# A change to a kernel

A Trainium2 kernel in raw Bass. Each change is traced through the code before it is run; then its result is given, and at the end why.

## The inputs

From the reference program:

~~~python
kernel_name = 'mk_gnn_resnorm_d4_gnn_r32_1eed57'
~~~

The reference program's inputs, by name, type and shape:

~~~text
x: float32 [50000, 128]
src: int32 [100000]
dst: int32 [100000]
L0_gnn_W1: float32 [128, 256]
L0_gnn_b1: float32 [256]
L0_gnn_W2: float32 [256, 128]
L0_gnn_b2: float32 [128]
L1_gnn_ws0: float32 [128, 256]
L1_gnn_wn0: float32 [128, 256]
L1_gnn_b0: float32 [256]
L1_gnn_ws1: float32 [256, 256]
L1_gnn_wn1: float32 [256, 256]
L1_gnn_b1: float32 [256]
L1_gnn_ws2: float32 [256, 128]
L1_gnn_wn2: float32 [256, 128]
L1_gnn_b2: float32 [128]
L2_gnn_W_msg: float32 [128, 128]
L2_gnn_b_msg: float32 [128]
L2_gnn_W_att: float32 [256, 1]
L2_gnn_b_att: float32 [1]
L2_gnn_W_ih: float32 [384, 128]
L2_gnn_b_ih: float32 [384]
L2_gnn_W_hh: float32 [384, 128]
L2_gnn_b_hh: float32 [384]
L2_gnn_gamma: float32 [128]
L2_gnn_beta: float32 [128]
L3_gnn_W_neigh: float32 [128, 128]
L3_gnn_b_neigh: float32 [128]
L3_gnn_W_self: float32 [128, 128]
L3_gnn_b_self: float32 [128]
~~~

## The kernel

This version passes the check below. Parts that the changes do not touch are left out, as marked.

~~~python
import math
from contextlib import ExitStack
import concourse.bass as bass
from concourse import mybir
F32 = mybir.dt.float32
F32R = mybir.dt.float32r
BF16 = mybir.dt.bfloat16
I32 = mybir.dt.int32
U32 = mybir.dt.uint32
ALU = mybir.AluOpType
ACT = mybir.ActivationFunctionType
AX_X = mybir.AxisListType.X
P = 128
# ... lines 14 to 18 left out
GRP = BLK * P
T = -(-NODES // GRP)
# ... lines 21 to 43 left out
MW = D + 4
# ... lines 45 to 69 left out
def is_first(t, slots=2):
    return isinstance(t, int) and t < slots
def wait_for(eng, sem, value):
    eng.wait_ge(sem, value)
    if not isinstance(value, int):
        eng.sem_inc(PASSED[0], 1)
PASSED = []
class Turn:
    def __init__(self, j, unroll, d):
# ... lines 79 to 81 left out
        self.n = self.use(2)
        self.r = d % 4
        self.e = d % 8
        self.m = self.use(4)
    def use(self, slots):
        if self.j is None:
            return self.d // slots
        return self.j * (self.unroll // slots) + self.d // slots
def over_groups(eng, stages, unroll=8):
    lim = T - 2
    def step(s):
        for lag, stage in stages:
            if 0 <= s - lag < T:
                stage(Turn(None, unroll, s - lag))
    most = max(lag for lag, _ in stages)
    head = max(2 + most, unroll)
    head += (T - 2 - head) % unroll
    for s in range(head):
        step(s)
    with eng.Fori(0, (lim - head) // unroll) as j:
        for o in range(unroll):
            for lag, stage in stages:
                stage(Turn(j, unroll, head + o - lag))
    for s in range(lim, T + most):
        step(s)
def col(tile, i, n=1):
    return tile[:, bass.ds(i, n)]
def group_of(table, t, b=BLK):
    v = table.rearrange("(t p b) f -> t p (b f)", p=P, b=b)
    return v[bass.ds(t, 1)].rearrange("o p f -> (o p) f")
def slab_of(table, t):
    return table[bass.ds(t, 1)].rearrange("o p f -> (o p) f")
def build_program(nc, x, src, dst, w1, b1, w2, b2, ws0, wn0, sb0, ws1, wn1, sb1, ws2, wn2, sb2,
                  w_msg, b_msg, w_att, b_att, w_ihT, b_ih, w_hhT, b_hh, gamma, beta,
                  w_nT, b_n, w_sT, b_s, out):
    top = ExitStack()
    def sb(name, shape, dt=F32):
        return top.enter_context(nc.sbuf_tensor(name, shape, dt))
    def dram(name, shape, dt=F32):
        return nc.dram_tensor(name, shape, dt, kind="Internal").ap()
    PASSED[:] = [top.enter_context(nc.semaphore("waits_passed"))]
    t_x0 = dram("t_x0", (2 * NPAD, D))
    t_h0 = dram("t_h0", (2 * NPAD, D))
    t_x1 = dram("t_x1", (2 * NPAD, D))
    t_h = dram("t_h", (2 * NPAD, HID))
    t_v = dram("t_v", (2 * NPAD, D))
    t_m = dram("t_m", (2 * NPAD, MW))
    t_x3 = dram("t_x3", (2 * NPAD, D))
    r1 = dram("r1", (NPAD, D))
# ... lines 131 to 136 stand in the diff
    dinv_d = dram("dinv_d", (T, GRP))
    inv_d = dram("inv_d", (T, GRP))
    idx = sb("idx", [P, SLOTS], U32)
    dcol = sb("dcol", [P, SLOTS])
    dsg = sb("dsg", [P, SLOTS])
    dinv_n = sb("dinv_n", [P, T * BLK])
    dinv2_n = sb("dinv2_n", [P, T * BLK])
    inv_n = sb("inv_n", [P, T * BLK])
    selfinv_n = sb("selfinv_n", [P, T * BLK])
    iota = sb("iota", [P, GRP])
    ident = sb("ident", [P, P])
    own = sb("own", [P, 1])
    general = sb("general", [P, 1], I32)
    own1 = sb("own1", [P, 1])
    id_own1 = sb("id_own1", [P, P])
    id_own = sb("id_own", [P, P])
    bn_acc = sb("bn_acc", [P, T + BLK - 1, 6])
    bn_mv = sb("bn_mv", [P, 2])
    bn_a = sb("bn_a", [P, 1])
    bn_c = sb("bn_c", [P, 1])
    w1_s = sb("w1_s", [P, HID])
    w2_s = sb("w2_s", [P, 2, D])
    b1_c = sb("b1_c", [P, 2])
    b2_r = sb("b2_r", [P, BLK, D])
# ... lines 161 to 170 left out
    wih_s = sb("wih_s", [P, 3 * D])
    whh_s = sb("whh_s", [P, 3 * D])
    bih_c = sb("bih_c", [P, 3])
    bhh_c = sb("bhh_c", [P, 3])
# ... lines 175 to 181 left out
    bank = [top.enter_context(nc.psum_tensor(f"bank{i}", [P, 512], F32)) for i in range(8)]
    class Phase:
# ... lines 184 to 191 left out
        def pair(self, name, shape, dt=F32, n=2):
            return [self.tile(f"{name}{u}", shape, dt) for u in range(n)]
        def sem(self, name):
            self.own_sems.append(nc.alloc_semaphore(f"{self.name}_{name}"))
            return self.own_sems[-1]
        def sems(self, name, n=2):
            return [self.sem(f"{name}{u}") for u in range(n)]
    def weight_loads():
# ... lines 200 to 203 left out
        loads = [
# ... lines 205 to 212 left out
            (wih_s[:, :], w_ihT), (whh_s[:, :], w_hhT), (wn_s[:, :], w_nT), (wsx_s[:, :], w_sT),
            (b1_c[:, :], column(b1, 2)), (sb1_c[:, :], column(sb1, 2)),
            (bih_c[:, :], column(b_ih, 3)), (bhh_c[:, :], column(b_hh, 3)),
# ... lines 216 to 224 left out
    def sort_edges():
        with ExitStack() as ctx:
# ... lines 227 to 252 left out
            sums = value[:, :, :, :].rearrange("p c o f -> p (c o f)")[:, 0:4 * 512]\
# ... lines 254 to 259 left out
            picked, moved, held, judged, judgement = (sem("picked"), sem("moved"), sem("held"), sem("judged"),
# ... lines 261 to 336 left out
            def _(act):
                act.wait_ge(turned, 1)
                act.activation(s_t[:, LEAD:LEAD + 512], bank[0][:, :], ACT.Copy).then_inc(kept, 1)
                act.activation(s_t[:, LEAD + 512:CW], bank[1][:, 0:CW - LEAD - 512], ACT.Copy).then_inc(kept, 1)
                act.wait_ge(moved, -(-EC // PACK))
                for n in (1, 3):
                    act.activation(sums[:, n, :, :].rearrange("p s f -> p (s f)"), bank[4 + n][:, :], ACT.Copy)\
                       .then_inc(held, 1)
            @block.vector
            def _(dve):
# ... lines 347 to 462 left out
                for n in (0, 2):
                    last = dve.tensor_copy(sums[:, n, :, :].rearrange("p s f -> p (s f)"), bank[4 + n][:, :])
                then(last)
                dve.wait_ge(held, 2)
                v = sums[:, :, :, :].rearrange("p n s f -> p (n s) f")[:, 0:SLOTS, :]
# ... lines 468 to 496 left out
    class EdgeRows:
        def __init__(self, ph, table, width, split=False):
# ... lines 499 to 507 left out
            self.gathered = ph.sems("rows_gathered", 2 * SG)
# ... lines 509 to 511 left out
        def batch(self, q):
            a, b = BATCH[q.r]
            if isinstance(q.t, int) and q.t >= T // SG * SG:
# ... lines 515 to 534 left out
        def fetch(self, pool):
            over_groups(pool, [(0, lambda q: self.gather(pool, q))])
        def arrived(self, eng, q):
            a, b = BATCH[q.r]
            c, d = self.batch(q)
            eng.wait_ge(self.gathered[q.e], q.use(8) * (16 * (b - a)) + 16 * (d - c))
# ... lines 541 to 543 left out
        def take_hi(self, act, q):
# ... lines 545 to 547 left out
            act.activation(self.hi[:, a:b, :], self.rows[:, a:b, :], ACT.Copy).then_inc(self.split, 1)
# ... lines 549 to 564 left out
        def on_vector(self, dve, stages, ahead=None):
            ahead = ahead or (3 if self.halves else 4)
            over_groups(dve, [(0, lambda q: self.aim(dve, q))] +
# ... lines 568 to 571 left out
        def sum_by_feature(self, pe, q, banks, close=True):
            todo = pieces(q.r, not (isinstance(q.t, int) and q.t >= T // SG * SG))
# ... lines 574 to 582 left out
    class LayerNorm:
# ... lines 584 to 607 left out
        def root(self, act, q):
            act.wait_ge(self.varied, q.t + 1)
            act.activation(self.std[q.u][:, :], self.var[q.u][:, :], ACT.Sqrt).then_inc(self.rooted, 1)
# ... lines 611 to 625 left out
    def load(sp, q, to, what, loaded, free=None, slots=2):
        if free is not None and not (isinstance(q.t, int) and q.t < slots):
            wait_for(sp, free, q.t - (slots - 1))
        sp.dma_start(to, what).then_inc(loaded, 16)
    def store(sp, q, to, what, made, stored):
        wait_for(sp, made, q.t + 1)
        sp.dma_start(to, what).then_inc(stored[q.d % len(stored)], 16)
    def all_stored(sp, *stored):
        for sems in stored:
            for u, sem in enumerate(sems):
                sp.wait_ge(sem, 16 * ((T + len(sems) - 1 - u) // len(sems)))
# ... lines 637 to 675 left out
    def general_sums(table, width, kind="rows"):
        JUNK = NPAD + P
        sums = sums_by_width[width]
        with ExitStack() as ctx:
            ph = Phase(ctx, f"sums{len(summed_for)}")
# ... lines 681 to 702 left out
            def _(sp):
# ... lines 704 to 709 left out
                view = sums[0:NPAD, :].rearrange("(t p b) f -> t p (b f)", p=P, b=BLK)
# ... lines 711 to 713 left out
                sp.dma_start(sums[NPAD:NPAD + P, 0:width], zero[:, 0:width]).then_inc(copied, 16)
                sp.dma_start(sums[JUNK:JUNK + P, 0:width], zero[:, 0:width]).then_inc(copied, 16)
# ... lines 716 to 720 left out
                if kind == "ones":
                    for k in range(BLK):
                        sp.dma_start(degs[:, :, k], sums[0:NPAD, :].rearrange("(t p b) f -> p t b f", p=P, b=BLK)
# ... lines 724 to 729 left out
                else:
                    sp.wait_ge(copied, 16 * moves)
                    sp.dma_start(table[0:NPAD, :], sums[0:NPAD, 0:width]).then_inc(copied, 16)
                    sp.wait_ge(copied, 16 * (moves + 1))
            @block.gpsimd
            def _(pool):
# ... lines 736 to 745 left out
                with pool.Fori(0, EC) as c:
# ... lines 747 to 758 left out
                    pool.indirect_dma_start(
                        out=sums, out_offset=bass.IndirectOffsetOnAxis(ap=to_now[:, :], axis=0),
# ... lines 761 to 881 left out
    def scale_degrees():
        with ExitStack() as ctx:
# ... lines 884 to 887 left out
            root = ph.tile("root", [T, GRP])
# ... lines 889 to 892 left out
            def _(sp):
                sp.dma_start(deg[:, :], deg_d).then_inc(got, 16)
                sp.wait_ge(made, 2)
                sp.dma_start(dinv_d, root[:, :]).then_inc(kept, 16)
# ... lines 897 to 899 left out
            def _(act):
                act.wait_ge(rooted, 1)
                act.activation(root[:, :], a[:, :], ACT.Sqrt).then_inc(rooted, 1)
            @block.tensor
            def _(pe):
                pe.wait_ge(made, 2)
                for i, tile in enumerate((root, b)):
# ... lines 907 to 911 left out
            def _(dve):
# ... lines 913 to 924 left out
                then(dve.reciprocal(root[:, :], root[:, :]))
# ... lines 926 to 934 left out
    def scale_x():
        with ExitStack() as ctx:
            ph = Phase(ctx, "sx")
            xin, xout = ph.pair("in", [P, GRP], n=4), ph.pair("out", [P, GRP], n=4)
            loaded, scaled, stored = ph.sems("loaded", 4), ph.sem("scaled"), ph.sems("stored", 4)
            block = ctx.enter_context(nc.Block())
            @block.sync
            def _(sp):
                over_groups(sp, [(0, lambda q: load_x(sp, q, xin, loaded, scaled)),
                                 (3, lambda q: store(sp, q, group_of(t_x0[0:NPAD, :], q.t), xout[q.r][:, :],
                                                     scaled, stored))])
                all_stored(sp, stored)
            @block.scalar
            def _(act):
                def scale(q):
# ... lines 950 to 952 left out
                    for b in range(BLK):
                        last = act.activation(xout[q.r][:, b * D:(b + 1) * D], xin[q.r][:, b * D:(b + 1) * D],
                                              ACT.Copy, scale=col(dinv_n, q.t * BLK + b))
                    last.then_inc(scaled, 1)
                over_groups(act, [(0, scale)])
    def load_x(sp, q, to, loaded, free):
        if isinstance(q.t, int) and q.t == T - 1:
            load(sp, q, to[q.d % len(to)][0:LASTP, :],
                 x[(T - 1) * GRP:NODES, :].rearrange("(p b) f -> p (b f)", b=BLK),
                 loaded[q.d % len(to)], free, len(to))
        else:
            load(sp, q, to[q.d % len(to)][:, :], group_of(x[0:(T - 1) * GRP, :], q.t),
                 loaded[q.d % len(to)], free, len(to))
    def gcn_first():
        with ExitStack() as ctx:
# ... lines 968 to 971 left out
            agg = ph.pair("agg", [P, GRP])
            hid = ph.pair("hid", [P, 2, GRP])
            hout, rout = ph.pair("hout", [P, GRP]), ph.pair("rout", [P, GRP])
            loaded, loaded_x, loaded_s = ph.sems("loaded"), ph.sems("loaded_x"), ph.sems("loaded_s")
            agged, relued, scaled, rested = ph.sem("agged"), ph.sem("relued"), ph.sem("scaled"), ph.sem("rested")
            hidden, lowered, link = ph.sem("hidden"), ph.sem("lowered"), ph.sem("link")
            st_h, st_r = ph.sems("stored_h"), ph.sems("stored_r")
# ... lines 979 to 983 left out
            def _(sp):
                over_groups(sp, [
                    (0, lambda q: load(sp, q, own_rows[q.u][:, :], own_group(t_x0, q.t), loaded[q.u], e.summed)),
                    (1, lambda q: load(sp, q, scale_row[q.u][:, :], row_of(dinv_d, q.t), loaded_s[q.u], agged)),
                    (6, lambda q: load_x(sp, q, xin, loaded_x, rested)),
                    (7, lambda q: store(sp, q, group_of(t_h0[0:NPAD, :], q.t), hout[q.u][:, :], scaled, st_h)),
                    (8, lambda q: store(sp, q, group_of(r1, q.t), rout[q.u][:, :], rested, st_r))])
                all_stored(sp, st_h, st_r)
            @block.tensor
            def _(pe):
                def sums(q):
# ... lines 995 to 1004 left out
                def up(q):
# ... lines 1006 to 1008 left out
                    for h in range(2):
                        last = pe.matmul(bank[2 + 4 * q.u + h][:, :], w1_s[:, h * P:(h + 1) * P], agg[q.u][:, :],
                                         start=True, stop=True)
                    last.then_inc(hidden, 1)
# ... lines 1013 to 1022 left out
                over_groups(pe, [(1, sums), (5, down), (3, up)])
            @block.scalar
            def _(act):
                def relu(q):
                    act.wait_ge(hidden, q.t + 1)
# ... lines 1028 to 1033 left out
                def scale(q):
                    act.wait_ge(lowered, q.t + 1)
                    if not is_first(q.t):
                        act.wait_ge(st_h[q.u], q.n * 16)
                        act.wait_ge(rested, q.t - 1)
                    for b in range(BLK):
                        last = act.activation(hout[q.u][:, b * D:(b + 1) * D],
                                              bank[4 + q.u][:, b * D:(b + 1) * D], ACT.Copy,
                                              scale=col(dinv_n, q.t * BLK + b))
                    last.then_inc(scaled, 1)
                over_groups(act, [(4, relu), (6, scale), (0, lambda q: e.take_hi(act, q))])
            @block.vector
            def _(dve):
                def scale_sums(q):
                    dve.wait_ge(e.summed, q.t + 1)
                    dve.wait_ge(loaded_s[q.u], q.n * 16 + 16)
                    if not is_first(q.t):
                        dve.wait_ge(hidden, q.t - 1)
                    dve.tensor_tensor(planes(agg[q.u]), nodes(bank[q.u]), planes(scale_row[q.u]), ALU.mult)\
                       .then_inc(agged, 1)
                def rest(q):
# ... lines 1055 to 1058 left out
                    for b in range(BLK):
                        f = slice(b * D, (b + 1) * D)
# ... lines 1061 to 1069 left out
    def gcn_second():
        with ExitStack() as ctx:
            ph = Phase(ctx, "g2")
            e = EdgeRows(ph, t_h0, D)
            agg = ph.pair("agg", [P, GRP])
            ln = LayerNorm(ph)
            rest, z, xout = ph.pair("rest", [P, GRP], n=4), ph.pair("z", [P, GRP], n=4), ph.pair("xout", [P, GRP])
            held, turned = ph.sem("held"), ph.sem("turned")
            loaded, added, stored = ph.sems("loaded", 4), ph.sem("added"), ph.sems("stored")
# ... lines 1079 to 1084 left out
            def _(sp):
                over_groups(sp, [
                    (3, lambda q: load(sp, q, rest[q.r][:, :], group_of(r1, q.t), loaded[q.r], added, 4)),
                    (9, lambda q: store(sp, q, group_of(t_x1[0:NPAD, :], q.t), xout[q.u][:, :], ln.applied,
                                        stored))])
                all_stored(sp, stored)
            @block.tensor
            def _(pe):
                def sums(q):
                    e.fetched(pe, q)
                    if not is_first(q.t):
                        pe.wait_ge(held, q.t - 1)
                    e.sum_by_feature(pe, q, [bank[q.u]]).then_inc(e.summed, 1)
                def turn(q):
                    pe.wait_ge(held, q.t + 1)
                    if not is_first(q.t):
                        pe.wait_ge(weighted, q.t - 1)
                    for b in range(BLK):
                        last = pe.transpose(bank[2 + q.u][:, b * P:(b + 1) * P],
                                            agg[q.u][:, b * P:(b + 1) * P], ident[:, :])
                    last.then_inc(turned, 1)
                over_groups(pe, [(3, turn), (1, sums)])
            @block.scalar
            def _(act):
                def hold(q):
# ... lines 1110 to 1112 left out
                    act.activation(planes(agg[q.u]), nodes(bank[q.u]), ACT.Copy).then_inc(held, 1)
                def weight(q):
# ... lines 1115 to 1117 left out
                    for b in range(BLK):
                        last = act.activation(scaled[q.u][:, b * D:(b + 1) * D],
                                              bank[2 + q.u][:, b * D:(b + 1) * D], ACT.Copy,
                                              scale=col(dinv_n, q.t * BLK + b))
                    last.then_inc(weighted, 1)
                def apply(q):
                    if not is_first(q.t):
                        act.wait_ge(stored[q.u], q.n * 16)
                    ln.normalise(act, q, xout[q.u], z[q.r])
                over_groups(act, [(2, hold), (4, weight), (6, lambda q: ln.root(act, q)), (8, apply)])
            @block.vector
            def _(dve):
                def add(q):
                    dve.wait_ge(weighted, q.t + 1)
                    dve.wait_ge(loaded[q.r], q.m * 16 + 16)
                    if not is_first(q.t, 4):
                        dve.wait_ge(ln.applied, q.t - 3)
# ... lines 1135 to 1137 left out
                    ln.take_stats(dve, q, z[q.r])
                e.on_vector(dve, [(7, lambda q: ln.invert(dve, q)), (5, add), (0, lambda q: e.prepare(dve, q))])
    def sage_first():
        with ExitStack() as ctx:
# ... lines 1142 to 1144 left out
            xt, agg = ph.pair("xt", [P, GRP], n=4), ph.pair("agg", [P, GRP])
            owned = ph.sem("owned")
            pre, hout = ph.pair("pre", [P, BLK * HID]), ph.pair("hout", [P, BLK * HID])
            loaded, turned, agged, link = ph.sems("loaded"), ph.sem("turned"), ph.sem("agged"), ph.sem("link")
            loaded_s = ph.sems("loaded_s")
            hidden, biased, relued, stored = ph.sem("hidden"), ph.sem("biased"), ph.sem("relued"), ph.sems("stored")
# ... lines 1151 to 1155 left out
            def _(sp):
                over_groups(sp, [
                    (0, lambda q: load(sp, q, own_rows[q.u][:, :], own_group(t_x1, q.t), loaded[q.u], owned)),
                    (2, lambda q: load(sp, q, scale_row[q.u][:, :], row_of(inv_d, q.t), loaded_s[q.u], agged)),
                    (7, lambda q: store(sp, q, group_of(t_h[0:NPAD, :], q.t), hout[q.u][:, :], relued, stored))])
                all_stored(sp, stored)
            @block.tensor
            def _(pe):
                def flip(q):
# ... lines 1165 to 1171 left out
                def sums(q):
# ... lines 1173 to 1176 left out
                def dense(q):
# ... lines 1178 to 1180 left out
                    for b in range(BLK):
                        to = bank[4 + 2 * q.u + b // 2][:, (b % 2) * HID:(b % 2 + 1) * HID]
                        pe.matmul(to, xt[q.r][:, b * P:(b + 1) * P], ws0_s[:, :], start=True, stop=False,
                                  skip_group_check=True)
                        last = pe.matmul(to, agg[q.u][:, b * P:(b + 1) * P], wn0_s[:, :], start=False,
                                         stop=True, skip_group_check=True)
                    last.then_inc(hidden, 1)
                over_groups(pe, [(1, flip), (2, sums), (4, dense)])
            @block.scalar
            def _(act):
                def turn(q):
                    act.wait_ge(owned, q.t + 1)
                    if not is_first(q.t, 4):
                        act.wait_ge(hidden, q.t - 3)
                    act.activation(xt[q.r][:, :], bank[2 + q.u][:, :], ACT.Copy).then_inc(turned, 1)
# ... lines 1196 to 1200 left out
                over_groups(act, [(2, turn), (6, relu), (0, lambda q: e.take_hi(act, q))])
            @block.vector
            def _(dve):
                def mean(q):
                    dve.wait_ge(turned, q.t + 1)
                    dve.wait_ge(e.summed, q.t + 1)
                    if not is_first(q.t):
                        dve.wait_ge(hidden, q.t - 1)
                    dve.scalar_tensor_tensor(out=planes(agg[q.u]), in0=planes(xt[q.r]), scalar=own[:, 0:1],
# ... lines 1210 to 1213 left out
                    dve.tensor_tensor(agg[q.u][:, :], agg[q.u][:, :], scale_row[q.u][:, :], ALU.mult)\
                       .then_inc(agged, 1)
                def bias(q):
                    dve.wait_ge(hidden, q.t + 1)
# ... lines 1218 to 1224 left out
    def sage_second():
        with ExitStack() as ctx:
# ... lines 1227 to 1230 left out
            ht, agg = ph.pair("ht", [P, 2, GRP]), ph.pair("agg", [P, 2, GRP])
            hid = ph.pair("hid", [P, 2, GRP])
            vout, rout = ph.pair("vout", [P, GRP]), ph.pair("rout", [P, GRP])
            loaded, loaded_x = ph.sems("loaded"), ph.sems("loaded_x")
            turned, agged, link, link2 = ph.sem("turned"), ph.sem("agged"), ph.sem("link"), ph.sem("link2")
            hidden, relued, lowered = ph.sem("hidden"), ph.sem("relued"), ph.sem("lowered")
            kept, added, rested = ph.sem("kept"), ph.sem("added"), ph.sem("rested")
            st_v, st_r = ph.sems("stored_v"), ph.sems("stored_r")
# ... lines 1239 to 1243 left out
            def _(sp):
                def loads(q):
                    load(sp, q, own_rows[q.u][:, :], own_group(t_h, q.t), loaded[q.u], e.summed)
                    load(sp, q, scale_row[q.u][:, :], row_of(inv_d, q.t), loaded[q.u], agged)
                over_groups(sp, [
                    (0, loads),
                    (2, lambda q: load(sp, q, xin[q.u][:, :], own_group(t_x1, q.t), loaded_x[q.u],
                                       rested)),
                    (3, lambda q: store(sp, q, group_of(t_v[0:NPAD, :], q.t), vout[q.u][:, :], kept, st_v)),
                    (3, lambda q: store(sp, q, group_of(r2, q.t), rout[q.u][:, :], rested, st_r))])
                all_stored(sp, st_v, st_r)
            @block.tensor
            def _(pe):
                def sums(q):
                    e.fetched(pe, q)
                    pe.wait_ge(loaded[q.u], q.n * 32 + 32)
                    if not (isinstance(q.t, int) and q.t < 1):
# ... lines 1261 to 1268 left out
                def across(q):
                    pe.wait_ge(agged, q.t + 1)
                    if not (isinstance(q.t, int) and q.t < 1):
                        pe.wait_ge(relued, q.t)
                    for o in range(2):
                        for k, (w, r) in enumerate(((ws1_s, ht), (wn1_s, agg))):
# ... lines 1275 to 1277 left out
                    last.then_inc(hidden, 1)
                def down(q):
                    pe.wait_ge(relued, q.t + 1)
                    if not (isinstance(q.t, int) and q.t < 1):
# ... lines 1282 to 1291 left out
                over_groups(pe, [(1, sums), (2, across), (3, down)])
            @block.scalar
            def _(act):
                def turn(q):
                    act.wait_ge(e.summed, q.t + 1)
                    if not is_first(q.t):
                        act.wait_ge(hidden, q.t - 1)
                    for h in range(2):
                        last = act.activation(ht[q.u][:, h, :], bank[2 + h][:, :], ACT.Copy)
                    last.then_inc(turned, 1)
                def relu(q):
                    act.wait_ge(hidden, q.t + 1)
# ... lines 1304 to 1309 left out
                def keep(q):
# ... lines 1311 to 1314 left out
                    act.activation(vout[q.u][:, :], bank[7][:, :], ACT.Copy).then_inc(kept, 1)
                over_groups(act, [(0, lambda q: e.take_hi(act, q)), (1, turn), (2, relu), (3, keep)])
            @block.vector
            def _(dve):
                def mean(q):
                    dve.wait_ge(turned, q.t + 1)
                    for h in range(2):
                        last = dve.scalar_tensor_tensor(out=planes(agg[q.u][:, h, :]), in0=planes(ht[q.u][:, h, :]),
# ... lines 1323 to 1326 left out
                    for h in range(2):
                        last = dve.tensor_tensor(agg[q.u][:, h, :], agg[q.u][:, h, :], scale_row[q.u][:, :],
                                                 ALU.mult)
                    last.then_inc(agged, 1)
                def rest(q):
# ... lines 1332 to 1336 left out
                       .then_inc(added, 1)
                    dve.wait_ge(added, q.t + 1)
                    dve.tensor_tensor(rout[q.u][:, :], rout[q.u][:, :],
                                      sb2_r[:, :, :].rearrange("p b f -> p (b f)"), ALU.add)\
                       .then_inc(link2, 1)
                    dve.wait_ge(link2, q.t + 1)
                    dve.wait_ge(kept, q.t + 1)
                    for b in range(BLK):
                        f = slice(b * D, (b + 1) * D)
                        last = dve.scalar_tensor_tensor(out=rout[q.u][:, f], in0=vout[q.u][:, f],
                                                        scalar=col(selfinv_n, q.t * BLK + b),
                                                        in1=rout[q.u][:, f], op0=ALU.mult, op1=ALU.add)
                    last.then_inc(rested, 1)
                e.on_vector(dve, [(0, lambda q: e.prepare_split(dve, q)), (1, mean), (3, rest)])
    def sage_third():
        with ExitStack() as ctx:
            ph = Phase(ctx, "s3")
            e = EdgeRows(ph, t_v, D)
            ln = LayerNorm(ph)
            rest, z, x2 = ph.pair("rest", [P, GRP]), ph.pair("z", [P, GRP], n=4), ph.pair("x2", [P, GRP])
            xt, mout = ph.pair("xt", [P, GRP]), ph.pair("mout", [P, BLK * MW])
            loaded, added, turned = ph.sems("loaded"), ph.sem("added"), ph.sem("turned")
            held, timed, biased = ph.sem("held"), ph.sem("timed"), ph.sem("biased")
            st_x, st_m = ph.sems("stored_x"), ph.sems("stored_m")
# ... lines 1361 to 1366 stand in the diff
                e.fetch(pool)
            @block.sync
            def _(sp):
# ... lines 1370 to 1379 stand in the diff
                    e.fetched(pe, q)
                    if not is_first(q.t):
                        pe.wait_ge(caught, q.t - 1)
                    e.sum_by_feature(pe, q, [bank[q.u]]).then_inc(e.summed, 1)
                def flip(q):
                    pe.wait_ge(caught, q.t + 1)
                    if not is_first(q.t):
                        pe.wait_ge(weighted, q.t - 1)
                    for b in range(BLK):
                        last = pe.transpose(bank[2 + q.u][:, b * P:(b + 1) * P],
                                            agg[q.u][:, b * P:(b + 1) * P], ident[:, :])
# ... lines 1391 to 1404 stand in the diff
                        last = pe.matmul(bank[6 + b // 2][:, (b % 2) * MW:(b % 2 + 1) * MW],
# ... lines 1406 to 1412 stand in the diff
                    act.wait_ge(e.summed, q.t + 1)
                    if not is_first(q.t):
                        act.wait_ge(flipped, q.t - 1)
                    act.activation(planes(agg[q.u]), nodes(bank[q.u]), ACT.Copy).then_inc(caught, 1)
                def weight(q):
                    act.wait_ge(flipped, q.t + 1)
                    if not is_first(q.t):
                        act.wait_ge(added, q.t - 1)
                    for b in range(BLK):
                        last = act.activation(scaled[q.u][:, b * D:(b + 1) * D],
                                              bank[2 + q.u][:, b * D:(b + 1) * D], ACT.Copy,
                                              scale=col(inv_n, q.t * BLK + b))
                    last.then_inc(weighted, 1)
                def apply(q):
                    if not is_first(q.t):
                        act.wait_ge(turned, q.t - 1)
                    ln.normalise(act, q, x2[q.u], z[q.r])
                def hold(q):
                    act.wait_ge(turned, q.t + 1)
# ... lines 1432 to 1439 stand in the diff
                    dve.wait_ge(weighted, q.t + 1)
                    dve.wait_ge(loaded[q.u], q.n * 16 + 16)
                    if not is_first(q.t, 4):
                        dve.wait_ge(ln.applied, q.t - 3)
                    dve.tensor_tensor(z[q.r][:, :], scaled[q.u][:, :], rest[q.u][:, :], ALU.add)\
                       .then_inc(added, 1)
                    dve.wait_ge(added, q.t + 1)
                    ln.take_stats(dve, q, z[q.r])
                def bias(q):
                    dve.wait_ge(timed, q.t + 1)
                    if not is_first(q.t):
                        dve.wait_ge(st_m[q.u], q.n * 16)
                        dve.wait_ge(st_a[q.u], q.n * 16)
                    for i in range(2):
                        dve.tensor_copy(asks[q.u][:, 2 * i:2 * i + 2],
                                        bank[6 + i][:, 0:2 * MW].rearrange("p (b f) -> p b f", f=MW)[:, :, D + 1])
                        last = dve.tensor_tensor(mout[q.u][:, i * 2 * MW:(i + 1) * 2 * MW],
                                                 bank[6 + i][:, 0:2 * MW],
                                                 bm_r[:, :, :].rearrange("p b f -> p (b f)"), ALU.add)
                    last.then_inc(biased, 1)
                e.on_vector(dve, [(12, bias), (7, lambda q: ln.invert(dve, q)), (5, add),
                                  (0, lambda q: e.prepare(dve, q))])
    def attend():
        XS = 8
        with ExitStack() as ctx:
            ph = Phase(ctx, "at")
            e = EdgeRows(ph, t_m, MW)
            x2 = ph.pair("x2", [P, GRP], n=XS)
            own_rows = ph.pair("own", [P, BLK * MW])
            asks, loaded_a = ph.pair("asks", [P, SGN]), ph.sems("loaded_a")
            logit, att = ph.pair("logit", [P, BLK]), ph.pair("att", [P, BLK])
            mine = ph.pair("mine", [P, BLK, D])
            agg = ph.pair("agg", [P, GRP])
            r, zg, mix, ng = (ph.pair(n, [P, GRP]) for n in ("r", "z", "mix", "n"))
            hn = ph.pair("hn", [P, GRP])
            loaded_x, loaded_m = ph.sems("loaded_x", XS), ph.sems("loaded_m")
# ... lines 1476 to 1481 stand in the diff
            stored = ph.sems("stored")
            block = ctx.enter_context(nc.Block())
            @block.gpsimd
            def _(pool):
                e.fetch(pool)
            @block.sync
            def _(sp):
                def load_asks(q):
                    s = q.d % XS
                    if q.r == 0:
                        if not is_first(q.t, XS):
                            wait_for(sp, opens, q.t - SG)
                        whole = not (isinstance(q.t, int) and q.t >= T // SG * SG)
                        n = SGN if whole else SGN // 2
                        sp.dma_start(asks[s // SG][:, 0:n],
                                     asks_d.rearrange("t f -> (t f)")[bass.ds(q.t * GRP, n)]
                                     .rearrange("(o f) -> o f", o=1).broadcast_to([P, n]))\
                          .then_inc(loaded_a[s // SG], 16)
                def loads(q):
# ... lines 1501 to 1506 stand in the diff
                all_stored(sp, stored)
            @block.tensor
            def _(pe):
                def sums(q):
                    e.fetched(pe, q)
                    pe.wait_ge(mailed, q.t + 1)
                    if not is_first(q.t):
                        pe.wait_ge(agged, q.t - 1)
                    e.sum_by_feature(pe, q, [bank[q.u]], close=False)
                    for b in range(BLK):
                        last = pe.matmul(nodes(bank[q.u])[:, b, :], mine[q.u][:, b, :],
                                         id_own[:, :], start=False, stop=(b == BLK - 1),
                                         skip_group_check=True)
                    last.then_inc(e.summed, 1)
                def gates(q):
                    pe.wait_ge(agged, q.t + 1)
                    pe.wait_ge(loaded_x[q.d % XS], q.use(XS) * 16 + 16)
                    if not is_first(q.t):
                        pe.wait_ge(opened, q.t - 1)
                    xq = x2[q.d % XS]
                    for g in range(2):
                        f = slice(g * P, (g + 1) * P)
                        to = bank[GATES[q.u][g]]
# ... lines 1530 to 1540 stand in the diff
            def _(act):
                def open_(q):
                    e.arrived(act, q)
                    act.wait_ge(loaded_a[q.d % XS // SG], q.use(XS) * 16 + 16)
                    e.free(act, q)
                    for k in range(*e.batch(q)):
                        last = act.activation(e.onehot[:, k, 0:WIDE[k]],
                                              asks[q.d % XS // SG][:, LOW[k]:LOW[k] + WIDE[k]], ACT.Sigmoid,
                                              bias=e.rows[:, e.ring(q) + k, D:D + 1])
                    last.then_inc(opens, 1)
                def weigh(q):
                    act.wait_ge(gated, q.t + 1)
                    act.activation(att[q.u][:, :], logit[q.u][:, :], ACT.Sigmoid).then_inc(weighed, 1)
                    act.wait_ge(weighed, q.t + 1)
                    if not is_first(q.t):
                        act.wait_ge(e.summed, q.t - 1)
                    for b in range(BLK):
                        last = act.activation(mine[q.u][:, b, :], own_rows[q.u][:, b * MW:b * MW + D],
                                              ACT.Copy, scale=att[q.u][:, b:b + 1])
                    last.then_inc(mailed, 1)
                def hold(q):
                    act.wait_ge(e.summed, q.t + 1)
                    if not is_first(q.t):
                        act.wait_ge(joined, q.t - 1)
                    act.activation(planes(agg[q.u]), nodes(bank[q.u]), ACT.Copy).then_inc(agged, 1)
# ... lines 1566 to 1569 left out
                    a, b = GATES[q.u]
                    act.activation(r[q.u][:, :], bank[a][:, :], ACT.Sigmoid, bias=brz_c[:, 0:1])
                    act.activation(zg[q.u][:, :], bank[b][:, :], ACT.Sigmoid, bias=brz_c[:, 1:2])\
                       .then_inc(opened, 1)
                def candidate(q):
                    act.wait_ge(mixed, q.t + 1)
                    act.activation(ng[q.u][:, :], mix[q.u][:, :], ACT.Tanh, bias=bih_c[:, 2:3])\
                       .then_inc(tanhed, 1)
                over_groups(act, [(4, hold), (6, candidate), (1, open_), (2, weigh), (5, gate)], XS)
            @block.vector
            def _(dve):
                def choose(q):
                    dve.wait_ge(opens, q.t + 1)
                    for k in range(*e.batch(q)):
                        hot = e.onehot[:, k, 0:WIDE[k]]
                        last = dve.scalar_tensor_tensor(out=hot, in0=iota[:, 0:WIDE[k]],
                                                        scalar=col(dcol, q.m * K + k), in1=hot,
                                                        op0=ALU.is_equal, op1=ALU.mult)
                    last.then_inc(e.ready, 1)
                def look(q):
                    dve.wait_ge(loaded_m[q.u], q.n * 16 + 16)
                    if not is_first(q.t):
                        dve.wait_ge(weighed, q.t - 1)
                    theirs = own_rows[q.u][:, :].rearrange("p (b f) -> p b f", b=BLK)
                    dve.tensor_tensor(logit[q.u][:, :], theirs[:, :, D], theirs[:, :, D + 1], ALU.add)\
# ... lines 1595 to 1605 stand in the diff
                    if not is_first(q.t):
                        dve.wait_ge(stored[q.u], q.n * 16)
                    dve.tensor_tensor(hn[q.u][:, :], x2[q.d % XS][:, :], ng[q.u][:, :], ALU.subtract)\
                       .then_inc(link3, 1)
                    dve.wait_ge(link3, q.t * 2 + 1)
                    dve.tensor_tensor(hn[q.u][:, :], hn[q.u][:, :], zg[q.u][:, :], ALU.mult)\
                       .then_inc(link3, 1)
                    dve.wait_ge(link3, q.t * 2 + 2)
                    dve.tensor_tensor(hn[q.u][:, :], hn[q.u][:, :], ng[q.u][:, :], ALU.add)\
                       .then_inc(moved, 1)
                    dve.wait_ge(moved, q.t + 1)
                    if isinstance(q.t, int) and q.t == T - 1:
                        for b in range(BLK):
                            dve.bn_stats(bn_acc[:, T - 1 + b, :], hn[q.u][:, b * P:b * P + LASTP])
                    else:
                        dve.bn_stats(bn_acc[:, bass.ds(q.t, 1), :].rearrange("p o s -> p (o s)"),
                                     hn[q.u][:, :])
                e.on_vector(dve, [(2, choose), (1, look), (6, move), (5, blend)], ahead=2)
    def batch_constants():
        with ExitStack() as ctx:
            ph = Phase(ctx, "bc")
            link, rooted = ph.sem("link"), ph.sem("rooted")
            block = ctx.enter_context(nc.Block())
            @block.scalar
# ... lines 1630 to 1645 left out
    def batch_normed():
        with ExitStack() as ctx:
            ph = Phase(ctx, "bn")
            ln = LayerNorm(ph)
            hin, xin = ph.pair("h", [P, GRP], n=4), ph.pair("x", [P, GRP], n=4)
            y, z, xout = ph.pair("y", [P, GRP]), ph.pair("z", [P, GRP]), ph.pair("xout", [P, GRP], n=4)
            loaded, scaled, summed = ph.sems("loaded", 4), ph.sem("scaled"), ph.sem("summed")
            turned, stored = ph.sem("turned"), ph.sems("stored", 4)
            block = ctx.enter_context(nc.Block())
            @block.sync
            def _(sp):
                def loads(q):
                    load(sp, q, hin[q.r][:, :], slab_of(hnt, q.t), loaded[q.r], scaled, 4)
                    load(sp, q, xin[q.r][:, :], slab_of(x2t, q.t), loaded[q.r], summed, 4)
                over_groups(sp, [
                    (0, loads),
                    (6, lambda q: store(sp, q, group_of(t_x3[0:NPAD, :], q.t), xout[q.r][:, :], ln.applied,
                                        stored))])
                all_stored(sp, stored)
            @block.scalar
            def _(act):
# ... lines 1667 to 1672 left out
                def apply(q):
                    if not is_first(q.t, 4):
                        act.wait_ge(stored[q.r], q.m * 16)
                    ln.normalise(act, q, xout[q.r], bank[q.r])
                over_groups(act, [(0, scale), (2, lambda q: ln.root(act, q)), (3, apply)])
            @block.tensor
            def _(pe):
                def turn(q):
                    pe.wait_ge(summed, q.t + 1)
                    if not is_first(q.t, 4):
                        pe.wait_ge(ln.applied, q.t - 3)
# ... lines 1684 to 1687 left out
                over_groups(pe, [(1, turn)])
            @block.vector
            def _(dve):
# ... lines 1691 to 1696 left out
                def gauge(q):
                    dve.wait_ge(turned, q.t + 1)
                    ln.take_stats(dve, q, bank[q.r])
                over_groups(dve, [(0, add), (1, gauge), (2, lambda q: ln.invert(dve, q))])
    def combine():
        with ExitStack() as ctx:
            ph = Phase(ctx, "cb")
            e = EdgeRows(ph, t_x3, D)
            ln = LayerNorm(ph)
            own_rows, xt, agg = ph.pair("own", [P, GRP]), ph.pair("xt", [P, GRP]), ph.pair("agg", [P, GRP])
            z, xout = ph.pair("z", [P, GRP], n=4), ph.pair("xout", [P, GRP])
            loaded, held, dense_done, added = ph.sems("loaded"), ph.sem("held"), ph.sem("dense"), ph.sem("added")
            stored = ph.sems("stored")
# ... lines 1710 to 1714 left out
            def _(sp):
                def leave(q):
                    if isinstance(q.t, int) and q.t == T - 1:
                        store(sp, q, out[(T - 1) * GRP:NODES, :].rearrange("(p b) f -> p (b f)", b=BLK),
                              xout[q.u][0:LASTP, :], ln.applied, stored)
                    else:
                        store(sp, q, group_of(out[0:(T - 1) * GRP, :], q.t), xout[q.u][:, :], ln.applied,
                              stored)
                over_groups(sp, [
                    (0, lambda q: load(sp, q, own_rows[q.u][:, :], own_group(t_x3, q.t),
                                       loaded[q.u], e.summed)),
                    (8, leave)])
                all_stored(sp, stored)
            @block.tensor
            def _(pe):
                def sums(q):
                    e.fetched(pe, q)
                    pe.wait_ge(loaded[q.u], q.n * 16 + 16)
                    if not is_first(q.t):
                        pe.wait_ge(held, q.t - 1)
# ... lines 1735 to 1739 left out
                def dense(q):
                    pe.wait_ge(held, q.t + 1)
                    if not is_first(q.t):
                        pe.wait_ge(added, q.t - 1)
                    for b in range(BLK):
                        to = bank[4 + q.u][:, b * D:(b + 1) * D]
                        pe.matmul(to, agg[q.u][:, b * P:(b + 1) * P], wn_s[:, :], start=True, stop=False,
                                  skip_group_check=True)
                        last = pe.matmul(to, xt[q.u][:, b * P:(b + 1) * P], wsx_s[:, :], start=False,
                                         stop=True, skip_group_check=True)
                    last.then_inc(dense_done, 1)
                over_groups(pe, [(1, sums), (3, dense)])
            @block.scalar
            def _(act):
                def hold(q):
# ... lines 1755 to 1757 left out
                    act.activation(planes(agg[q.u]), nodes(bank[q.u]), ACT.Copy)
                    act.activation(xt[q.u][:, :], bank[2 + q.u][:, :], ACT.Copy).then_inc(held, 1)
                def apply(q):
                    if not is_first(q.t):
                        act.wait_ge(stored[q.u], q.n * 16)
                    ln.normalise(act, q, xout[q.u], z[q.r])
                over_groups(act, [(2, hold), (5, lambda q: ln.root(act, q)), (7, apply)])
            @block.vector
            def _(dve):
                def add(q):
                    dve.wait_ge(dense_done, q.t + 1)
                    if not is_first(q.t, 4):
                        dve.wait_ge(ln.applied, q.t - 3)
# ... lines 1771 to 1774 left out
                    ln.take_stats(dve, q, z[q.r])
                e.on_vector(dve, [(6, lambda q: ln.invert(dve, q)), (4, add), (0, lambda q: e.prepare(dve, q))])
    def fold_weights():
        with ExitStack() as ctx:
# ... lines 1779 to 1782 left out
            def _(dve):
                dve.tensor_tensor(brz_c[:, :], bih_c[:, 0:2], bhh_c[:, 0:2], ALU.add)
# ... lines 1785 to 1842 left out
~~~

## The check

Each version is built for the chip and then run in the instruction-level simulator with its race detector on. The run must end, and the outputs must be finite and agree with the reference within bounds. A version can fail by a data race, a semaphore race, a deadlock, NaN or inf, wrong values, a read of memory that it has not written, or a refusal by the build. The simulator fills memory that was never written with NaN and refuses most reads of bytes that still belong to an earlier tile.

## Change 1, to the kernel above

~~~diff
--- before.py
+++ after.py
@@ -131,6 +131,7 @@
     r2 = dram("r2", (NPAD, D))
     x2t = dram("x2t", (T, P, GRP))
     hnt = dram("hnt", (T, P, GRP))
+    hxt = dram("hxt", (T, P, GRP))
     sums_by_width = {w: dram(f"sums_{w}", (NPAD + 2 * P, w)) for w in (D, MW, HID)}
     asks_d = dram("asks_d", (T, GRP))
     deg_d = dram("deg_d", (T, GRP))
@@ -1361,6 +1362,7 @@
             scaled, weighted = ph.pair("scaled", [P, GRP]), ph.sem("weighted")
             agg, caught, flipped = ph.pair("agg", [P, GRP]), ph.sem("caught"), ph.sem("flipped")
             asks, st_a = ph.pair("asks", [P, BLK]), ph.sems("stored_a")
+            hx, st_h, noted, hidden = ph.pair("hx", [P, GRP]), ph.sems("stored_h"), ph.sem("noted"), ph.sem("hidden")
             block = ctx.enter_context(nc.Block())
             @block.gpsimd
             def _(pool):
@@ -1370,10 +1372,11 @@
                 over_groups(sp, [
                     (4, lambda q: load(sp, q, rest[q.u][:, :], group_of(r2, q.t), loaded[q.u], added)),
                     (11, lambda q: store(sp, q, slab_of(x2t, q.t), xt[q.u][:, :], held, st_x)),
+                    (13, lambda q: store(sp, q, slab_of(hxt, q.t), hx[q.u][:, :], noted, st_h)),
                     (13, lambda q: store(sp, q, group_of(t_m[0:NPAD, :], q.t), mout[q.u][:, :], biased, st_m)),
                     (13, lambda q: store(sp, q, asks_d[bass.ds(q.t, 1), :].rearrange("o (p b) -> (o p) b", b=BLK),
                                          asks[q.u][:, :], biased, st_a))])
-                all_stored(sp, st_x, st_m, st_a)
+                all_stored(sp, st_x, st_m, st_a, st_h)
             @block.tensor
             def _(pe):
                 def sums(q):
@@ -1391,14 +1394,18 @@
                     last.then_inc(flipped, 1)
                 def turn(q):
                     pe.wait_ge(ln.applied, q.t + 1)
-                    if not is_first(q.t):
-                        pe.wait_ge(held, q.t - 1)
+                    if not (isinstance(q.t, int) and q.t < 1):
+                        pe.wait_ge(held, q.t)
                     for b in range(BLK):
-                        last = pe.transpose(bank[4 + q.u][:, b * P:(b + 1) * P],
+                        last = pe.transpose(bank[4][:, b * P:(b + 1) * P],
                                             x2[q.u][:, b * D:(b + 1) * D], ident[:, :])
                     last.then_inc(turned, 1)
                 def message(q):
                     pe.wait_ge(held, q.t + 1)
+                    if not (isinstance(q.t, int) and q.t < 1):
+                        pe.wait_ge(noted, q.t)
+                    pe.matmul(bank[5][:, :], whh_s[:, 2 * P:3 * P], xt[q.u][:, :], start=True, stop=True)\
+                      .then_inc(hidden, 1)
                     if not (isinstance(q.t, int) and q.t < 1):
                         pe.wait_ge(biased, q.t)
                     for b in range(BLK):
@@ -1406,7 +1413,7 @@
                                          xt[q.u][:, b * P:(b + 1) * P], wm_s[:, :], start=True, stop=True,
                                          skip_group_check=True)
                     last.then_inc(timed, 1)
-                over_groups(pe, [(9, turn), (3, flip), (1, sums), (11, message)])
+                over_groups(pe, [(3, flip), (1, sums), (11, message), (9, turn)])
             @block.scalar
             def _(act):
                 def catch(q):
@@ -1432,8 +1439,14 @@
                     if not is_first(q.t):
                         act.wait_ge(st_x[q.u], q.n * 16)
                         act.wait_ge(timed, q.t - 1)
-                    act.activation(xt[q.u][:, :], bank[4 + q.u][:, :], ACT.Copy).then_inc(held, 1)
-                over_groups(act, [(2, catch), (10, hold), (4, weight), (6, lambda q: ln.root(act, q)), (8, apply)])
+                    act.activation(xt[q.u][:, :], bank[4][:, :], ACT.Copy).then_inc(held, 1)
+                def note(q):
+                    act.wait_ge(hidden, q.t + 1)
+                    if not is_first(q.t):
+                        act.wait_ge(st_h[q.u], q.n * 16)
+                    act.activation(hx[q.u][:, :], bank[5][:, :], ACT.Copy).then_inc(noted, 1)
+                over_groups(act, [(2, catch), (12, note), (10, hold), (4, weight), (6, lambda q: ln.root(act, q)),
+                                  (8, apply)])
             @block.vector
             def _(dve):
                 def add(q):
@@ -1476,6 +1489,7 @@
             opens, weighed = ph.sem("opens"), ph.sem("weighed")
             gated, mailed, agged = ph.sem("gated"), ph.sem("mailed"), ph.sem("agged")
             crossed, opened, mixed, tanhed = ph.sem("crossed"), ph.sem("opened"), ph.sem("mixed"), ph.sem("tanhed")
+            hx, loaded_h = ph.pair("hx", [P, GRP], n=XS), ph.sems("loaded_h", XS)
             joined = ph.sem("joined")
             GATES = ((3, 4), (2, 7))
             link, link3, moved = ph.sem("link"), ph.sem("link3"), ph.sem("moved")
@@ -1501,6 +1515,7 @@
                     s = q.d % XS
                     load(sp, q, x2[s][:, :], slab_of(x2t, q.t), loaded_x[s], moved, XS)
                     load(sp, q, own_rows[q.u][:, :], own_group(t_m, q.t), loaded_m[q.u], mailed)
+                    load(sp, q, hx[s][:, :], slab_of(hxt, q.t), loaded_h[s], mixed, XS)
                 over_groups(sp, [(0, load_asks), (3, loads),
                                  (10, lambda q: store(sp, q, slab_of(hnt, q.t), hn[q.u][:, :], moved, stored))],
                             XS)
@@ -1530,11 +1545,9 @@
                         pe.matmul(to[:, :], wih_s[:, f], agg[q.u][:, :], start=True, stop=False)
                         last = pe.matmul(to[:, :], whh_s[:, f], xq[:, :], start=False, stop=True)
                     last.then_inc(crossed, 1)
-                    if not (isinstance(q.t, int) and q.t < 1):
-                        pe.wait_ge(mixed, q.t)
-                    f = slice(2 * P, 3 * P)
-                    pe.matmul(bank[5][:, :], whh_s[:, f], xq[:, :], start=True, stop=True)
-                    pe.matmul(bank[6][:, :], wih_s[:, f], agg[q.u][:, :], start=True, stop=True)\
+                    if not is_first(q.t):
+                        pe.wait_ge(mixed, q.t - 1)
+                    pe.matmul(bank[5 + q.u][:, :], wih_s[:, 2 * P:3 * P], agg[q.u][:, :], start=True, stop=True)\
                       .then_inc(joined, 1)
                 over_groups(pe, [(5, gates), (3, sums)], XS)
             @block.scalar
@@ -1595,11 +1608,12 @@
                        .then_inc(gated, 1)
                 def blend(q):
                     dve.wait_ge(opened, q.t + 1)
-                    dve.wait_ge(joined, q.t + 1)
-                    dve.scalar_tensor_tensor(out=mix[q.u][:, :], in0=bank[5][:, :], scalar=bhh_c[:, 2:3],
+                    dve.wait_ge(loaded_h[q.d % XS], q.use(XS) * 16 + 16)
+                    dve.scalar_tensor_tensor(out=mix[q.u][:, :], in0=hx[q.d % XS][:, :], scalar=bhh_c[:, 2:3],
                                              in1=r[q.u][:, :], op0=ALU.add, op1=ALU.mult).then_inc(link, 1)
                     dve.wait_ge(link, q.t + 1)
-                    dve.tensor_tensor(mix[q.u][:, :], mix[q.u][:, :], bank[6][:, :], ALU.add)\
+                    dve.wait_ge(joined, q.t + 1)
+                    dve.tensor_tensor(mix[q.u][:, :], mix[q.u][:, :], bank[5 + q.u][:, :], ALU.add)\
                        .then_inc(mixed, 1)
                 def move(q):
                     dve.wait_ge(tanhed, q.t + 1)
~~~

### Trace

1. The hunks in order.
- DRAM tensor `hxt` (T, P, GRP) is added.
- `sage_third` gains the tile pair `hx`, two semaphores `st_h`, and `noted` and `hidden`.
- Its sync queue gains a store of `hx` at lag 13, and `all_stored` gains `st_h`.
- On PE, `turn` uses only bank 4 and waits `held >= t`. `message` gains a matmul into bank 5. The stage order becomes flip, sums, message, turn.
- On ScalarE, `hold` reads bank 4, and a new `note` at lag 12 copies bank 5 to `hx`.
- `attend` gains eight `hx` tiles, eight `loaded_h` semaphores and a third load.
- `gates` loses the `whh_s` matmul for the candidate and alternates banks 5 and 6. `blend` reads `hx` and waits `joined` later.

2. Bank 4 in `sage_third`. Does turn(t) overwrite it before hold(t-1) has read it? `pe.wait_ge(held, q.t)` needs t increments, the last from hold(t-1).
- Group 0 has no wait and nothing earlier.
- Group 1 waits for 1, group 10 for 10, and group T-1 for T-1.
- hold(t) keeps `act.wait_ge(turned, q.t + 1)`.

Write and read alternate, so one bank suffices.

3. Bank 5. message(t) waits `noted >= t`, so note(t-1) has copied the bank. note(t) waits `hidden >= t+1`, which the bank's own matmul increments. Banks 0-1 serve sums, 2-3 flip and 6-7 message, so no live pair of engines shares bank 5 unsynchronised. The matmul has `start=True, stop=True` and writes 512 fp32 columns, exactly one bank. The Trainium skill's PSUM page allows one bank per matmul and clears the whole bank's bits at `first_mm`; no other group is open there.

4. Operands of that matmul. `whh_s[:, 2 * P:3 * P]` is [128,128] fp32 in SBUF and `xt[q.u]` is [128,512] fp32. `xt` is written by hold(t), and `held >= t+1` is waited at the top of `message`. `whh_s` is filled by the `weight_loads` list, which also has the other weights. The previous product used `x2` loaded from `x2t`, which is the stored `xt`, so the value is the same.

5. Is `xt` overwritten under the new reader? hold(t) waits `timed >= t-1`, covering message(t-2). `timed` rides on the last matmul, issued after the bank-5 matmul. The skill's TensorE page states that matmuls complete in program order, so the increment covers both.

6. `hx` in `sage_third`. note(t) writes slot t%2 after `st_h[q.u] >= n*16`.
- t=2 has n=1, so 16, the store of group 0.
- t=3 needs 16 on the other semaphore.
- t=10 has n=5, so 80.

The store waits `noted >= t+1`. Each semaphore has one DMA in flight, because store t+2 follows note(t+2), which waited for store t. No intermediate count can be met by another DMA.

7. Does the new order deadlock? Take step s=20.
- PE runs flip(17), sums(19), message(9), turn(11).
- ScalarE runs catch(18), note(8), hold(10), weight(16), root(14), apply(12).
- message(9) needs `noted >= 9`, that is note(8), in ScalarE's same step. Before it stands catch(18), which needs sums(18) of PE step 19. note(8) needs message(8), PE step 19, and the store of group 6, sync step 19.
- turn(11) needs apply(11), ScalarE step 19, and hold(10), step 20. hold(10) needs turn(10) of PE step 19, message(8) of step 19, and the `xt` store of group 8, sync step 19.
- message(9) also needs bias(8), DVE step 20 in relative lag, which needs message(8), PE step 19.

PE may wait for the same step of ScalarE and DVE, but those wait only for PE's earlier step.

8. Sync queue at step 19: the `rest` load of group 15 needs add(13), DVE step 18. The `xt` store of 8 needs hold(8), ScalarE step 18. The `hx` store of 6 needs note(6), step 18. The m and asks stores of 6 need bias(6), step 18. All are earlier, so no cycle closes. In the tail the same lags run down, with `0 <= s - lag < T` dropping finished stages.

9. Loop heads. ScalarE's largest lag becomes 12, so `head` is at least 14 and note in the loop has t >= 2, which agrees with its unconditional wait. Sync's largest lag stays 13. The head is padded so that `(T - 2 - head) % unroll` is zero.

10. DRAM hand-over. `all_stored(sp, st_x, st_m, st_a, st_h)` waits for both final counts on `st_h`, as `16 * ((T + 1 - u) // 2)`. `attend` reads `hxt` in a later block, through the same `slab_of` view. All T slabs are written in full.

11. `attend` load of `hx`. Slot t%8 is refilled after `mixed >= t-7`, so blend(t-8) has finished. Its first instruction reads `hx`, and `dve.wait_ge(link, q.t + 1)` precedes the instruction that increments `mixed`. blend(t) waits `loaded_h[t%8] >= use(8)*16+16`: t=0 16, t=8 32, t=17 48 on slot 1. One load per semaphore is in flight. The load stands at sync lag 3 and waits on work eight groups old; the earlier `moved` wait in the same function is stronger.

12. Banks 5 and 6 in `attend`. gates(t) waits `mixed >= t-1`, so blend(t-2) has read bank `5 + q.u`. blend(t) reads it after `joined >= t+1`. At t=2 the wait is for 1, blend(0). `GATES` uses 3,4 and 2,7, sums 0,1; no overlap.

13. Waits that went with the removed block. `mixed >= t` in gates(t) is weaker by one group now. Did anything rest on it?
- `agg`: `hold` waits `joined >= t-1`, still the last reader of `agg`.
- `x2`: its refill waits `moved`.
- `mix`: move(t-1) precedes blend(t) on DVE and waits `tanhed >= t`, so candidate(t-2) has read `mix`.
- `r` and `zg`: the guard of `gate` is in left-out lines. The old wait in gates(t-1) covered blend(t-2) but not move(t-2), which reads `zg` later, so it could not have been the whole guard. An explicit `moved`-type wait would also cover `r`; this is inferred, not seen.

14. Operand rules in `blend`. The first instruction takes `hx` and `r`, both SBUF at partition 0; the second takes `mix` and one PSUM bank. The one-PSUM-input limit holds. `note` is ScalarE reading fp32 PSUM into SBUF, which is legal.

15. Space. `sage_third` grows by 2 x 2048 = 4096 bytes per partition, `attend` by 8 x 2048 = 16384. The `EdgeRows` tiles and several global tiles are left out, so no total can be formed. Semaphores grow by four and by eight; the total is not printed.

16. Weighing. No printed line opens a race, cycle or wrong value. The riskiest new access is the bank-5 rewrite each group, closed by `pe.wait_ge(noted, q.t)`. What remains is 16 KiB of `attend` space and the unseen guard of `gate`. A pass is forecast.

Verdict before the run: it passes the check (chance of passing: 83 in 100).

### Result

The version passed the check. It also gave the right result on a Trainium2 chip.

## Why change 1 passed

A near version deadlocked:

~~~text
DeadlockException: Deadlock detected!
simulate(): machine quiescent with 14 timeline(s) still parked — deadlock:
  Core 0: DVE waits for SP, SP waits for DVE.
  The program has branches, so an instruction said to be still to come may never run.
  Core 0: DVE is stuck at I-22309 (TensorTensor, kernel.py:1622): at_stored0 (Sem142) is 0 and must be >= 16. SP I-20815 (DMACopy, kernel.py:633) would add 16, but comes 1 instruction after I-20813, where SP is stuck; 12 more instructions would add to it.
[cut]
~~~

From that version to this one:

~~~diff
--- before.py
+++ after.py
@@ -1490,5 +1490,5 @@
             gated, mailed, agged = ph.sem("gated"), ph.sem("mailed"), ph.sem("agged")
             crossed, opened, mixed, tanhed = ph.sem("crossed"), ph.sem("opened"), ph.sem("mixed"), ph.sem("tanhed")
-            hx, loaded_h = ph.pair("hx", [P, GRP], n=4), ph.sems("loaded_h", 4)
+            hx, loaded_h = ph.pair("hx", [P, GRP], n=XS), ph.sems("loaded_h", XS)
             joined = ph.sem("joined")
             GATES = ((3, 4), (2, 7))
@@ -1516,5 +1516,5 @@
                     load(sp, q, x2[s][:, :], slab_of(x2t, q.t), loaded_x[s], moved, XS)
                     load(sp, q, own_rows[q.u][:, :], own_group(t_m, q.t), loaded_m[q.u], mailed)
-                    load(sp, q, hx[q.r][:, :], slab_of(hxt, q.t), loaded_h[q.r], mixed, 4)
+                    load(sp, q, hx[s][:, :], slab_of(hxt, q.t), loaded_h[s], mixed, XS)
                 over_groups(sp, [(0, load_asks), (3, loads),
                                  (10, lambda q: store(sp, q, slab_of(hnt, q.t), hn[q.u][:, :], moved, stored))],
@@ -1609,6 +1609,6 @@
                 def blend(q):
                     dve.wait_ge(opened, q.t + 1)
-                    dve.wait_ge(loaded_h[q.r], q.m * 16 + 16)
-                    dve.scalar_tensor_tensor(out=mix[q.u][:, :], in0=hx[q.r][:, :], scalar=bhh_c[:, 2:3],
+                    dve.wait_ge(loaded_h[q.d % XS], q.use(XS) * 16 + 16)
+                    dve.scalar_tensor_tensor(out=mix[q.u][:, :], in0=hx[q.d % XS][:, :], scalar=bhh_c[:, 2:3],
                                              in1=r[q.u][:, :], op0=ALU.add, op1=ALU.mult).then_inc(link, 1)
                     dve.wait_ge(link, q.t + 1)
~~~

In `attend` the store of `hn` stands behind the loads on one sync queue. At step t+10 sync issues load(t+7), then store(t). On DVE, move(t+2) waits `stored[q.u]` for store(t), and `[..., (6, move), (5, blend)]` puts move(t+2) before blend(t+3). So load(t+7) must not wait for blend(t+3) or later.

The line that keeps this right is `load(sp, q, hx[s][:, :], slab_of(hxt, q.t), loaded_h[s], mixed, XS)`. With eight slots, load(t+7) waits `mixed >= t`, that is blend(t-1), which DVE runs before move(t+2).

The near version passed 4 there. Load(7) then waited `mixed >= 4`, blend(3). Blend(3) stands behind move(2), move(2) waits `stored[0] >= 16` for store(0), and store(0) stands behind load(7). The message fits: DVE is stuck at a TensorTensor on `at_stored0`, which is 0 and must be 16, and SP is stuck just before the store that would add 16. The message does not name the wait where SP is stuck, but it says that SP waits for DVE. Between load(7) and store(0) only two waits count DVE work: `mixed` of the `hx` load, and `moved` of store(0), which move(0) has already met; so SP is stuck at the `hx` load.

The rule is in-order issue on each queue, from the code and the message.

The trace in hindsight. The forecast was right. Step 11 decided it: the `hx` refill waits on blend(t-8), and the `moved` wait beside it is at least as strong. It did not walk the ring from load to `hn` store to move to blend, which is where four slots break; steps 7 and 8 walked rings only in `sage_third`.



Step 13 rested on left-out lines for the guard of `gate` on `r` and `zg`, step 15 on unprinted space and semaphore totals, and step 7 on the unprinted shift in `on_vector`. The passing run settles these for the simulator: it built, ended, and raised no race. The chip run gave the right result.

To carry over. When a load with a slot-reuse wait is added to an in-order queue that also issues stores, find the group each wait names, and check that its producer does not stand behind an instruction that needs a later store of the same queue. Count with the actual slots and lags.
